# A change to a kernel

A Trainium2 kernel in Tile for eight cores. Each change is traced through the code before it is run; then its result is given, and at the end why.

## The inputs

From the reference program:

~~~python
kernel_name = 'mk_macaron_d1_jaxref_r4_4761e6'
_drawn_inputs = setup_float32
def setup_float32(seed: int=0):
    np.random.seed(seed)
    _w = jnp.asarray
    def _L0_attn_setup():
        import jax, jax.numpy as jnp
        import numpy as np
        H = 256
        B_SZ = 4
        L = 512
        key = jax.random.key(0)
        ks = jax.random.split(key, 7)
        s_in = 1.0 / np.sqrt(H)
        x = jax.random.normal(ks[0], (B_SZ, L, H), dtype=jnp.float32)
        W_proj = jax.random.uniform(ks[1], (4 * H, H), minval=-s_in, maxval=s_in, dtype=jnp.float32)
        W_delta = jax.random.uniform(ks[2], (H, H), minval=-s_in, maxval=s_in, dtype=jnp.float32)
        b_delta = jax.random.uniform(ks[3], (H,), minval=-s_in, maxval=s_in, dtype=jnp.float32)
        A = 0.02 * jax.random.normal(ks[4], (1, 1, H), dtype=jnp.float32)
        Bp = 0.02 * jax.random.normal(ks[5], (1, H, 1), dtype=jnp.float32)
        D = jnp.ones((1,), dtype=jnp.float32)
        return {'x': x, 'W_proj': W_proj, 'A': A, 'Bp': Bp, 'D': D, 'W_delta': W_delta, 'b_delta': b_delta}
    _L0_attn_in = _L0_attn_setup()
    def _L0_ffn_setup():
        import math
        import jax, jax.numpy as jnp
        import numpy as np
        CAPACITY_FACTOR = 1.25
        key = jax.random.key(0)
        ks = jax.random.split(key, 5)
        B, S, H, F, E = (4, 1024, 256, 256, 32)
        scale_in = 1.0 / math.sqrt(H)
        scale_mid = 1.0 / math.sqrt(F)
        return {'x': jax.random.normal(ks[0], (B, S, H), dtype=jnp.float32), 'w_router': jax.random.normal(ks[1], (H, E), dtype=jnp.float32) * scale_in, 'w_gate': jax.random.normal(ks[2], (E, H, F), dtype=jnp.float32) * scale_in, 'w_up': jax.random.normal(ks[3], (E, H, F), dtype=jnp.float32) * scale_in, 'w_down': jax.random.normal(ks[4], (E, F, H), dtype=jnp.float32) * scale_mid}
    _L0_ffn_in = _L0_ffn_setup()
    _d = {'L0_attn_x': _L0_attn_in['x'], 'L0_attn_W_proj': _L0_attn_in['W_proj'], 'L0_attn_A': _L0_attn_in['A'], 'L0_attn_Bp': _L0_attn_in['Bp'], 'L0_attn_D': _L0_attn_in['D'], 'L0_attn_W_delta': _L0_attn_in['W_delta'], 'L0_attn_b_delta': _L0_attn_in['b_delta'], 'L0_ffn_w_router': _L0_ffn_in['w_router'], 'L0_ffn_w_gate': _L0_ffn_in['w_gate'], 'L0_ffn_w_up': _L0_ffn_in['w_up'], 'L0_ffn_w_down': _L0_ffn_in['w_down']}
    _x0 = _d['L0_attn_x']
    _d['L0_attn_x'] = jax.random.normal(jax.random.fold_in(jax.random.key(0), 1), (8, 2048, 256), dtype=_x0.dtype)
    del _x0
    return _d
def setup_float32(seed=0):
    import zlib
    import numpy as np
    out = dict(_drawn_inputs(seed))
    spreads = {}
    factors = {}
    for name, (base, spread) in spreads.items():
        noise = np.random.default_rng([zlib.crc32(name.encode()), seed]).standard_normal(out[name].shape)
        drawn = base * np.exp(spread * noise) if base else spread * noise
        out[name] = jnp.asarray(drawn.astype(out[name].dtype))
    for name, factor in factors.items():
        out[name] = (out[name] * factor).astype(out[name].dtype)
    return out
def setup_inputs():
    return {k: jnp.asarray(v).astype(jnp.bfloat16) for k, v in setup_float32(0).items()}
~~~

## The kernel

This version passes the check below. Lines that stand in the diff are not repeated here, as marked.

~~~python
# ... lines 1 to 3 stand in the diff
    PhysicalAddress,
    get_dma_mask_from_physical,
    logical_to_physical_core_id,
)
dt = mybir.dt
AF = mybir.ActivationFunctionType
ALU = mybir.AluOpType
AX = mybir.AxisListType
P, H, E, NT, L = 128, 256, 32, 16, 2048
# ... lines 13 to 18 stand in the diff
def input_shard_spec():
    return {"L0_attn_x": (("core_a", "core_b", "hbm"), None, None)}
class K:
    pass
def load_consts(k):
    nc, cp = k.nc, k.cp
    ident = np.eye(P, dtype=np.float32)
    tri = np.triu(np.ones((P, P), np.float32), 1)
    rev = np.tile((E - np.arange(E)).astype(np.float32), (P, 1))
    pidx = np.arange(P, dtype=np.float32)[:, None]
    oio = np.tile(np.arange(OV, dtype=np.float32), (P, 1))
    eio = np.tile(np.arange(E, dtype=np.float32), (P, 1))
    packed = np.concatenate([ident, tri, rev, pidx, oio, eio], 1)
    c = nc.inline_tensor(np.ascontiguousarray(packed), "kconst")
    ct = cp.tile([P, packed.shape[1]], F32, name="ct")
    nc.scalar.dma_start(out=ct[:], in_=c[:, :])
    k.identf = ct[:, 0:P]
    k.rev = ct[:, 2 * P : 2 * P + E]
    k.pidx = ct[:, 2 * P + E : 2 * P + E + 1]
    q = 2 * P + E + 1
    k.oio = ct[:, q : q + OV]
    k.eio = ct[:, q + OV : q + OV + E]
    k.ident = cp.tile([P, P], BF, name="ident")
    nc.vector.tensor_copy(k.ident[:], ct[:, 0:P])
    k.tri = cp.tile([P, P], BF, name="tri")
    nc.vector.tensor_copy(k.tri[:], ct[:, P : 2 * P])
    k.ones = cp.tile([P, 512], BF, name="ones")
    nc.vector.memset(k.ones[:], 1.0)
    k.zero = cp.tile([P, E], BF, name="zero")
    nc.vector.memset(k.zero[:], 0.0)
    k.nhalf = cp.tile([P, GT], F32, name="nhalf")
    nc.vector.memset(k.nhalf[:], -0.5)
    before = np.zeros((8, P, 8), np.float32)
    for r in range(8):
        before[r, :, :r] = 1.0
    btab = nc.inline_tensor(before, "kbefore")
    k.before = cp.tile([P, 8], F32, name="before")
    pid = nc.sync.partition_id()
    nc.sync.dma_start(
        out=k.before[:],
        in_=btab[bass.ds(pid, 1), :, :].rearrange("a p r -> (a p) r"),
    )
    wr = cp.tile([P, 2, E], BF, name="wr")
    nc.scalar.dma_start(
        out=wr[:], in_=k.ins["L0_ffn_w_router"].rearrange("(k p) e -> p k e", p=P)
    )
    k.wr = wr
def load_expert_weights(k):
    nc = k.nc
    W = k.W
    for q in range(8):
        es = slice(4 * q, 4 * q + 4)
        for kk in range(2):
            rows = slice(kk * P, (kk + 1) * P)
            for s, name in ((2 * kk, "L0_ffn_w_gate"), (2 * kk + 1, "L0_ffn_w_up"), (4 + kk, "L0_ffn_w_down")):
                nc.sync.dma_start(
# ... lines 75 to 100 stand in the diff
    for kk in range(2):
        for j in range(GT):
            nc.tensor.transpose(tp[:, kk, j, :], src[:, g * GT + j, kk * P : (kk + 1) * P], k.ident[:])
# ... lines 104 to 110 stand in the diff
    for j in range(GT):
        for kk in range(2):
            nc.tensor.matmul(
                lg[:, j, :], lhsT=xnT[:, kk, j * P : (j + 1) * P], rhs=k.wr[:, kk, :], start=kk == 0, stop=kk == 1
            )
    ts = slice(g * GT, (g + 1) * GT)
    mx = sp.tile([P, GT], F32, name="mx")
    nc.vector.tensor_reduce(mx[:], lg[:], AX.X, ALU.max)
    nc.vector.tensor_tensor(f.ds[:, ts, :], lg[:], mx[:].unsqueeze(2).to_broadcast([P, GT, E]), ALU.subtract)
    sc = sp.tile([P, GT, E], F32, name="sc")
    revb = k.rev.unsqueeze(1).to_broadcast([P, GT, E])
    nc.vector.scalar_tensor_tensor(sc[:], f.ds[:, ts, :], 0.0, revb, ALU.is_equal, ALU.mult)
    nc.vector.tensor_reduce(f.fi[:, ts], sc[:], AX.X, ALU.max)
    nc.vector.tensor_tensor(
        f.oh[:, ts, :], revb, f.fi[:, ts].unsqueeze(2).to_broadcast([P, GT, E]), ALU.is_equal
    )
    rk = k.pp.tile([P, GT, E], F32, name="pC")
    oh = f.oh
    t0 = g * GT
    nc.tensor.matmul(
        rk[:].rearrange("p j e -> p (j e)"),
        lhsT=k.tri[:],
        rhs=oh[:, ts, :].rearrange("p j e -> p (j e)"),
        start=True,
        stop=False,
    )
    for j in range(1, GT):
        for jj in range(j):
            nc.tensor.matmul(
                rk[:, j, :],
                lhsT=k.ones[:, 0:P],
                rhs=oh[:, t0 + jj, :],
                start=False,
                stop=False,
                skip_group_check=True,
            )
    nc.tensor.matmul(
        rk[:],
        lhsT=k.ones[:, 0:P],
        rhs=f.run[:].unsqueeze(1).to_broadcast([P, GT, E]),
        start=False,
        stop=True,
    )
    part = sp.tile([P, E], BF, name="part")
    with nc.allow_low_precision(reason="counts up to 16 are exact in bf16"):
        nc.vector.tensor_reduce(part[:], oh[:, ts, :].rearrange("p j e -> p e j"), AX.X, ALU.add)
    run = sp.tile([P, E], BF, name="run")
    nc.vector.tensor_tensor(run[:], f.run[:], part[:], ALU.add)
    f.run = run
    rs = sp.tile([P, GT, E], F32, name="rs")
    nc.vector.tensor_tensor(rs[:], rk[:], oh[:, ts, :], ALU.mult)
    nc.vector.tensor_reduce(f.rank[:, ts], rs[:], AX.X, ALU.add)
    row = sp.tile([P, GT], F32, name="row")
    nc.vector.scalar_tensor_tensor(row[:], f.fi[:, ts], -float(L), f.rank[:, ts], ALU.mult, ALU.add)
    ri = sp.tile([P, GT], I32, name="ri")
    nc.vector.tensor_scalar(ri[:], row[:], float(E * L), None, ALU.add)
    for j in range(GT):
        sc_i = nc.gpsimd.indirect_dma_start(
            out=f.xbuf[:, :],
            out_offset=bass.IndirectOffsetOnAxis(ap=ri[:, j : j + 1], axis=0),
            in_=f.xn[:, t0 + j, :],
            in_offset=None,
        )
# ... lines 174 to 189 stand in the diff
    prv = sp.tile([P, 8, E], F32, name="prv")
    nc.vector.tensor_tensor(prv[:], every[:], k.before[:].unsqueeze(2).to_broadcast([P, 8, E]), ALU.mult)
    prior = sp.tile([P, E], F32, name="prior")
    nc.vector.tensor_reduce(prior[:], prv[:].rearrange("p r e -> p e r"), AX.X, ALU.add)
    room = sp.tile([P, E], F32, name="room")
    nc.vector.tensor_scalar(room[:], prior[:], -1.0, float(CAP), ALU.mult, ALU.add)
    na = sp.tile([P, E], F32, name=f"na{f.i}")
    nc.vector.scalar_tensor_tensor(na[:], room[:], 0.0, cnt[:], ALU.max, ALU.min)
    c1 = sp.tile([P, E], I32, name="c1")
# ... lines 199 to 213 stand in the diff
        nc.vector.tensor_tensor(sel[:], ohf[:], v[:].unsqueeze(1).to_broadcast([P, NT, E]), ALU.mult)
# ... lines 215 to 237 stand in the diff
    nc.vector.tensor_reduce(se[:], ex[:], AX.X, ALU.add)
    gt = sp.tile([P, NT], F32, name="gt")
# ... lines 240 to 278 stand in the diff
            tp = k.pp.tile([P, 2, 2, P], BF, name="pA")
            for b in range(2):
                for kk in range(2):
                    nc.tensor.transpose(tp[:, kk, b, :], xb[:, 2 * hf + b, kk * P : (kk + 1) * P], k.ident[:])
            xT = sp.tile([P, 2, 2, P], BF, name="xT")
            nc.vector.tensor_copy(xT[:], tp[:])
            gp = k.pp.tile([P, 2, 2, P], F32, name="pB")
            up = k.pp.tile([P, 2, 2, P], F32, name="pC")
            for dst, s in ((gp, 0), (up, 1)):
                for b in range(2):
                    for j in range(2):
                        for kk in range(2):
                            nc.tensor.matmul(
                                dst[:, b, j, :],
                                lhsT=W[:, e0 + b, 2 * kk + s, j * P : (j + 1) * P],
                                rhs=xT[:, kk, b, :],
                                start=kk == 0,
                                stop=kk == 1,
                            )
            si = sp.tile([P, 2, 2, P], BF, name="si")
            nc.scalar.activation(si[:], gp[:], AF.Silu)
            hT = sp.tile([P, 2, 2, P], BF, name="hT")
            nc.vector.tensor_tensor(hT[:], up[:], si[:], ALU.mult)
            yp = k.pp.tile([P, 2, H], F32, name="pD")
            for b in range(2):
                for j in range(2):
                    nc.tensor.matmul(
# ... lines 306 to 321 stand in the diff
        xb = sp.tile([P, H], BF, name="xb")
        nc.gpsimd.indirect_dma_start(
            out=xb[:],
            out_offset=None,
            in_=f.xbuf[:, :],
            in_offset=bass.IndirectOffsetOnAxis(ap=f.orow[:, o : o + 1], axis=0),
        )
        tp = k.pp.tile([P, 2, P], BF, name="pA")
        for kk in range(2):
            nc.tensor.transpose(tp[:, kk, :], xb[:, kk * P : (kk + 1) * P], k.ident[:])
        xT = sp.tile([P, 2, P], BF, name="xT")
        nc.vector.tensor_copy(xT[:], tp[:])
        gu = k.pp.tile([P, 2, H], F32, name="pB")
        for kk in range(2):
            nc.tensor.matmul(
                gu[:],
                lhsT=xT[:, kk, :],
                rhs=W[:, bass.ds(ev, 1), 2 * kk : 2 * kk + 2, :].rearrange("p a c f -> p (a c) f"),
                start=kk == 0,
                stop=kk == 1,
            )
        si = sp.tile([P, H], BF, name="si")
        nc.scalar.activation(si[:], gu[:, 0, :], AF.Silu)
        hh = sp.tile([P, H], BF, name="hho")
        nc.vector.tensor_tensor(hh[:], gu[:, 1, :], si[:], ALU.mult)
        tp2 = k.pp.tile([P, 2, P], BF, name="pA")
        for kk in range(2):
            nc.tensor.transpose(tp2[:, kk, :], hh[:, kk * P : (kk + 1) * P], k.ident[:])
        hT = sp.tile([P, 2, P], BF, name="hT")
        nc.scalar.copy(hT[:], tp2[:])
        yp = k.pp.tile([P, H], F32, name="pD")
        for j in range(2):
            nc.tensor.matmul(
                yp[:],
                lhsT=hT[:, j, :],
                rhs=W[:, bass.ds(ev, 1), 4 + j, :].rearrange("p a f -> p (a f)"),
                start=j == 0,
                stop=j == 1,
# ... lines 360 to 366 stand in the diff
        t = g * GT + j
        yg = sp.tile([P, H], BF, name="yg")
        nc.gpsimd.indirect_dma_start(
            out=yg[:],
            out_offset=None,
            in_=f.ybuf[:, :],
            in_offset=bass.IndirectOffsetOnAxis(ap=f.slot[:, t : t + 1], axis=0),
        )
        nc.vector.scalar_tensor_tensor(
            dst(t), yg[:], f.gate[:, t : t + 1], f.base[:, t, :], ALU.mult, ALU.add
        )
def attn_weights(k):
    nc, sp, cp, ins = k.nc, k.sp, k.cp, k.ins
    wp = ins["L0_attn_W_proj"]
    wall = sp.tile([P, 6, H], BF, name="wall")
    for i, r0 in enumerate((0, 512, 768)):
        nc.scalar.dma_start(
            out=wall[:, 2 * i : 2 * i + 2, :], in_=wp[r0 : r0 + H, :].rearrange("(c p) h -> p c h", p=P)
        )
    wd = sp.tile([P, 2, H], BF, name="wd")
    nc.scalar.dma_start(out=wd[:], in_=ins["L0_attn_W_delta"].rearrange("(c p) h -> p c h", p=P))
    vecs = sp.tile([P, 3, 2], BF, name="vecs")
    with nc.allow_non_contiguous_dma(reason="256-element vectors"):
        nc.scalar.dma_start(out=vecs[:, 0, :], in_=ins["L0_attn_A"].rearrange("a b (c p) -> p (a b c)", p=P))
        nc.scalar.dma_start(out=vecs[:, 1, :], in_=ins["L0_attn_Bp"].rearrange("a (c p) b -> p (a b c)", p=P))
        nc.scalar.dma_start(out=vecs[:, 2, :], in_=ins["L0_attn_b_delta"].rearrange("(c p) -> p c", p=P))
        dv = sp.tile([P, 1], BF, name="dv")
        nc.scalar.dma_start(out=dv[:], in_=ins["L0_attn_D"][:].unsqueeze(0).to_broadcast([P, 1]))
    k.vec = cp.tile([P, 3, 2], F32, name="vec")
    nc.vector.tensor_copy(k.vec[:], vecs[:])
    dvf = sp.tile([P, 1], F32, name="dvf")
    nc.vector.tensor_copy(dvf[:], dv[:])
    def tr(src):
        tp = k.pp.tile([P, 2, H], BF, name="pA")
        for c in range(2):
            for kk in range(2):
                nc.tensor.transpose(tp[:, kk, c * P : (c + 1) * P], src[:, c, kk * P : (kk + 1) * P], k.ident[:])
        return tp
    tp = tr(wd)
    wdT = sp.tile([P, 2, H], BF, name="wdT")
    nc.vector.tensor_copy(wdT[:], tp[:])
    tp = tr(wall[:, 2:4, :])
    k.wcT = cp.tile([P, 2, H], F32, name="wcT")
    nc.vector.tensor_copy(k.wcT[:], tp[:])
    k.wc = cp.tile([P, 2, H], BF, name="wc")
    nc.vector.tensor_copy(k.wc[:], wall[:, 2:4, :])
    tp = tr(wall[:, 4:6, :])
    k.wrT = cp.tile([P, 2, H], BF, name="wrT")
    nc.vector.tensor_scalar(k.wrT[:], tp[:], dvf[:], None, ALU.mult)
    wf = k.pp.tile([P, 2, H], F32, name="pB")
    for kk in range(2):
        for m in range(2):
            nc.tensor.matmul(
                wf[:, kk, :], lhsT=wall[:, m, kk * P : (kk + 1) * P], rhs=wdT[:, m, :], start=m == 0, stop=m == 1
            )
    k.wfT = cp.tile([P, 2, H], BF, name="wfT")
    nc.vector.tensor_copy(k.wfT[:], wf[:])
def attn_front_group(k, a, g):
    nc, sp = k.nc, k.sp
    layernorm_group(k, k.res, g, a.xl)
    transpose_group(k, a.xl, g, a.xlT[:, :, g * 512 : (g + 1) * 512])
    for c in range(2):
        for j in range(GT):
            t = g * GT + j
            nc.tensor.matmul(
                a.G[c][:, 0 : H + 1],
                lhsT=a.xl[:, t, c * P : (c + 1) * P],
                rhs=a.xl[:, t, 0 : H + 1],
                start=t == 0,
                stop=t == NT - 1,
            )
    for c in range(2):
        z = k.pp.tile([P, 512], F32, name="pB")
        for kk in range(2):
            nc.tensor.matmul(
                z[:],
                lhsT=k.wfT[:, kk, c * P : (c + 1) * P],
                rhs=a.xlT[:, kk, g * 512 : (g + 1) * 512],
                start=kk == 0,
                stop=kk == 1,
            )
# ... lines 448 to 461 stand in the diff
                a.dl[:, c, hf * 1024 : (hf + 1) * 1024],
                AF.Exp,
                scale=k.vec[:, 0, c : c + 1],
            )
    s = sp.tile([P, 2], F32, name="ssum")
    uc = sp.tile([P, 2], F32, name="uc")
    junk = sp.tile([P, H], F32, name="junk")
    for c in range(2):
        nc.vector.tensor_copy(s[:, c : c + 1], a.G[c][:, H : H + 1])
    for c in range(2):
        nc.vector.scalar_tensor_tensor(
            junk[:], a.G[c][:, 0:H], 1.0, k.wc[:, c, :], ALU.mult, ALU.mult, accum_out=uc[:, c : c + 1]
        )
    cp_ = k.pp.tile([P, 2], F32, name="pD")
    for c in range(2):
        for kk in range(2):
            nc.tensor.matmul(
                cp_[:, c : c + 1],
                lhsT=k.wcT[:, kk, c * P : (c + 1) * P],
                rhs=s[:, kk : kk + 1],
                start=kk == 0,
                stop=kk == 1,
            )
    sc = sp.tile([P, 2, 2], F32, name="scal")
    nc.vector.tensor_tensor(sc[:, 0, :], uc[:], k.vec[:, 1, :], ALU.mult)
    nc.vector.tensor_tensor(sc[:, 1, :], cp_[:], k.vec[:, 1, :], ALU.mult)
    a.dg = sp.tile([P, 2, 2, P], BF, name="dg")
    for w in range(2):
        for c in range(2):
            nc.vector.tensor_scalar(a.dg[:, w, c, :], k.identf, sc[:, w, c : c + 1], None, ALU.mult)
def attn_out_tile(k, a, t):
    nc = k.nc
    o = k.pp.tile([P, H], F32, name="pD")
    cols = slice(t * P, (t + 1) * P)
    nc.tensor.matmul(o[:], lhsT=a.xlT[:, 0, cols], rhs=k.wrT[:, 0, :], start=True, stop=False)
    for c in range(2):
        hc = slice(c * P, (c + 1) * P)
        for w, src in enumerate((a.ex, a.cs)):
            nc.tensor.matmul(
                o[:, hc], lhsT=src[:, c, cols], rhs=a.dg[:, w, c, :], start=False, stop=False, skip_group_check=True
            )
    nc.tensor.matmul(
        o[:], lhsT=a.xlT[:, 1, cols], rhs=k.wrT[:, 1, :], start=False, stop=True
    )
# ... lines 506 to 515 stand in the diff
    f.fi = sp.tile([P, NT], F32, name="fi")
    f.rank = sp.tile([P, NT], F32, name="rank")
    f.run = k.zero
    f.xbuf, f.ybuf = k.xbuf, k.ybuf
    return f
def kernel(tc, ins, outs):
    nc = tc.nc
    k = K()
    k.nc, k.tc, k.ins = nc, tc, ins
    out = outs[0]
    with (
        tc.sbuf_pool(name="const", bufs=1) as cp,
        tc.sbuf_pool(name="work", bufs=1) as sp1,
        tc.sbuf_pool(name="rot", bufs=2) as sp2,
        tc.tile_pool(name="psum", bufs=2, space=bass.MemoryType.PSUM) as pp,
    ):
# ... lines 532 to 538 stand in the diff
        k.cp, k.sp, k.pp = cp, SP(), pp
        x = sp1.tile([P, NT, H], BF, name="x")
        xsrc = ins["L0_attn_x"][0].rearrange("(t p) h -> p t h", p=P)
        for g in range(NG):
            nc.sync.dma_start(out=x[:, g * GT : (g + 1) * GT, :], in_=xsrc[:, g * GT : (g + 1) * GT, :])
        k.xbuf = nc.dram_tensor("xbuf", [E * L, H], BF)
        k.ybuf = nc.dram_tensor("ybuf", [(E + OV) * P, H], BF)
        load_consts(k)
# ... lines 547 to 583 stand in the diff
            ffn_combine_group(k, f3, g, lambda t: ot[:, t, :])
        NODES = 256
        with tc.collective(replica_groups=[list(range(8))], shared_outs=[t[:, :, :] for t in gath], sems=NG) as cc:
            for arm in tc.SwitchCoreId([ET.Pool], n=NODES):
                me = arm.logical % 8
                first = arm.logical - me
                phys = [logical_to_physical_core_id(first + r, arm.node_id_4, trn_type="TRN2") for r in range(8)]
                masks = [get_dma_mask_from_physical(phys[r], phys[0]) for r in range(8)]
                if me == 0:
                    cc.wait_entry_barrier(synchronizes=[t[:, :, :] for t in gath])
                    for g in range(NG):
                        cc.wait_inc(cc.sems[g], sum(popcount(m) for m in masks[1:]), acquire=[gath[g][:, :, :]])
                else:
                    pa = PhysicalAddress.from_phys(phys[0])
                    for g in range(NG):
                        cc.remote_dma(
                            out_ap=gath[g][me - 1].rearrange("(t p) h -> p t h", p=P),
                            in_ap=ot[:, g * GT : (g + 1) * GT, :],
                            remote_sem=cc.sems[g],
                            pid=pa.pnc,
                            routing_id=pa.rid,
                            dma_engine_mask=masks[me],
                        )
        pid = nc.partition_id()
        with tc.If(pid == 0):
            for g in range(NG):
                rows = slice(g * GT * P, (g + 1) * GT * P)
                nc.scalar.dma_start(
                    out=out[0, rows, :].rearrange("(t p) h -> p t h", p=P), in_=ot[:, g * GT : (g + 1) * GT, :]
                )
                nc.sync.dma_start(out=out[1:8, rows, :], in_=gath[g][:, :, :])
~~~

## The check

Each version is built for the chip and then run in the instruction-level simulator with its race detector on. The run must end, and the outputs must be finite and agree with the reference within bounds. A version can fail by a data race, a semaphore race, a deadlock, NaN or inf, wrong values, a read of memory that it has not written, or a refusal by the build. The simulator fills memory that was never written with NaN and refuses most reads of bytes that still belong to an earlier tile. Tile gives a tile its slot at its first write; tiles of one tag take their slots in the order in which the code first writes them, while other ready work may be reordered; a deadlock over slots is found when the kernel is built.

## Change 1, to the kernel above

~~~diff
--- before.py
+++ after.py
@@ -1,3 +1,4 @@
+import contextlib
 import numpy as np
 from concourse import mybir, bass
 from concourse.libnrt import (
@@ -13,6 +14,7 @@
 NG, GT = 4, 4
 CAP = 640
 OV = 15
+NB = 48
 EPS = 1e-5
 F32, BF, I32 = dt.float32, dt.bfloat16, dt.int32
 ET = mybir.EngineType
@@ -75,26 +77,41 @@
                     out=W[:, es, s, :],
                     in_=k.ins[name][es, rows, :].rearrange("e p f -> p e f"),
                 )
-def layernorm_group(k, src, g, dst):
+def layernorm_group(k, src, g, dst, base=None):
     nc, sp = k.nc, k.sp
     st = sp.tile([P, GT, 6], F32, name="ln_st")
     mv = sp.tile([P, GT, 2], F32, name="ln_mv")
     for j in range(GT):
         nc.vector.bn_stats(st[:, j, :], src[:, g * GT + j, :])
         nc.vector.bn_aggr(mv[:, j, :], st[:, j, :])
-    ve = sp.tile([P, GT], F32, name="ln_ve")
-    nc.vector.tensor_scalar(ve[:], mv[:, :, 1], EPS, None, ALU.add)
     rstd = sp.tile([P, GT], F32, name="ln_rstd")
-    nc.gpsimd.tensor_tensor(rstd[:], ve[:], k.nhalf[:], ALU.pow)
+    nc.vector.tensor_scalar(rstd[:], mv[:, :, 1], EPS, -0.5, ALU.add, ALU.pow)
+    nb = sp.tile([P, GT], F32, name="ln_nb")
+    nc.vector.scalar_tensor_tensor(nb[:], mv[:, :, 0], -1.0, rstd[:], ALU.mult, ALU.mult)
     for j in range(GT):
-        nc.vector.tensor_scalar(
+        nc.scalar.activation(
             dst[:, g * GT + j, 0:H],
             src[:, g * GT + j, :],
-            mv[:, j, 0:1],
-            rstd[:, j : j + 1],
-            ALU.subtract,
-            ALU.mult,
-        )
+            AF.Identity,
+            bias=nb[:, j : j + 1],
+            scale=rstd[:, j : j + 1],
+        )
+    if base is None:
+        return
+    hs = sp.tile([P, GT], F32, name="ln_hs")
+    nc.vector.tensor_scalar(hs[:], rstd[:], 0.5, 1.0, ALU.mult, ALU.add)
+    hb = sp.tile([P, GT], F32, name="ln_hb")
+    nc.vector.tensor_scalar(hb[:], nb[:], 0.5, None, ALU.mult)
+    def finish():
+        for j in range(GT):
+            nc.scalar.activation(
+                base[:, g * GT + j, :],
+                src[:, g * GT + j, :],
+                AF.Identity,
+                bias=hb[:, j : j + 1],
+                scale=hs[:, j : j + 1],
+            )
+    return finish
 def transpose_group(k, src, g, dst):
     nc = k.nc
     tp = k.pp.tile([P, 2, GT, P], BF, name="pA")
@@ -104,7 +121,7 @@
     nc.scalar.copy(dst, tp[:].rearrange("p k j t -> p k (j t)"))
 def ffn_front_group(k, f, g):
     nc, sp = k.nc, k.sp
-    layernorm_group(k, f.src, g, f.xn)
+    finish = layernorm_group(k, f.src, g, f.xn, f.base)
     xnT = sp.tile([P, 2, GT * P], BF, name="xnT")
     transpose_group(k, f.xn, g, xnT[:])
     lg = k.pp.tile([P, GT, E], F32, name="pB")
@@ -174,16 +191,14 @@
         key = f"scatter{f.i}"
         k.tc.declare_no_dep(sc_i.ins, group=key, reason="each token has a row of its own")
         k.tc.add_to_no_dep_group(key, sc_i.ins)
-    nc.vector.scalar_tensor_tensor(
-        f.base[:, ts, :], f.xn[:, ts, :], 0.5, f.src[:, ts, :], ALU.mult, ALU.add
-    )
+    finish()
 def ffn_counts(k, f):
     nc, sp = k.nc, k.sp
     cps = k.pp.tile([P, E], F32, name="pB")
     nc.tensor.matmul(cps[:], lhsT=k.ones[:, 0:P], rhs=f.run[:], start=True, stop=True)
     cnt = sp.tile([P, E], F32, name="cnt")
     nc.vector.tensor_copy(cnt[:], cps[:])
-    every = sp.tile([P, 8, E], F32, name=f"every{f.i}")
+    every = sp.tile([P, 8, E], F32, name="every")
     with k.tc.collective(replica_groups=[list(range(8))], shared_outs=[every[:]], sems=1) as cc:
         inc = cc.remote_dma_broadcast_einops(every[:], cnt[:], remote_sem=cc.sems[0], repeat="R p e -> S p R e")
         cc.wait_inc(cc.sems[0], inc, acquire=[every[:]])
@@ -199,15 +214,58 @@
     nc.vector.tensor_scalar(c1[:], na[:], 127.0, None, ALU.add)
     c2 = sp.tile([P, E], I32, name="c2")
     nc.vector.tensor_scalar(c2[:], c1[:], 7, None, ALU.arith_shift_right)
-    ov = sp.tile([P, E], F32, name="ov")
-    nc.vector.tensor_scalar(ov[:], c2[:], -1.0, 0.0, ALU.add, ALU.max)
-    cum = sp.tile([P, E], F32, name=f"cum{f.i}")
-    nc.vector.tensor_tensor_scan(cum[:], k.ones[:, 0:E], ov[:], 0.0, ALU.mult, ALU.add)
-    obase = sp.tile([P, E], F32, name=f"obase{f.i}")
-    nc.vector.tensor_tensor(obase[:], cum[:], ov[:], ALU.subtract)
-    tot = sp.tile([P, 1], I32, name=f"tot{f.i}")
-    nc.vector.tensor_copy(tot[:], cum[:, E - 1 : E])
-    f.na, f.cum, f.obase, f.tot = na, cum, obase, tot
+    nb = sp.tile([P, E], F32, name="nb")
+    nc.vector.tensor_scalar(nb[:], c2[:], -float(f.skip), 0.0, ALU.add, ALU.max)
+    cum = sp.tile([P, E], F32, name="cum")
+    nc.vector.tensor_tensor_scan(cum[:], k.ones[:, 0:E], nb[:], 0.0, ALU.mult, ALU.add)
+    bb = sp.tile([P, E], F32, name="bb")
+    nc.vector.tensor_tensor(bb[:], cum[:], nb[:], ALU.subtract)
+    f.tot = sp.tile([P, 1], I32, name=f"tot{f.i}")
+    nc.vector.tensor_copy(f.tot[:], cum[:, E - 1 : E])
+    def col(name):
+        return sp.tile([P, 1], F32, name=name)
+    done, eo, bo, no = sp.tile([P, E], F32, name="done"), col("eo"), col("bo"), col("no")
+    nc.vector.scalar_tensor_tensor(done[:], cum[:], k.pidx, k.ones[:, 0:E], ALU.is_le, ALU.mult, accum_out=eo[:])
+    dm = sp.tile([P, E], F32, name="dm")
+    nc.vector.scalar_tensor_tensor(dm[:], done[:], 1.0, nb[:], ALU.mult, ALU.mult, accum_out=bo[:])
+    dn = sp.tile([P, E], F32, name="dn")
+    nc.vector.scalar_tensor_tensor(dn[:], k.eio, eo[:], na[:], ALU.is_equal, ALU.mult, accum_out=no[:])
+    jo = col("jo")
+    nc.vector.tensor_scalar(jo[:], k.pidx, bo[:], float(f.skip), ALU.subtract, ALU.add)
+    vals = sp.tile([P, 3], F32, name="vals")
+    nc.vector.scalar_tensor_tensor(vals[:, 0:1], eo[:], float(E), eo[:], ALU.is_lt, ALU.mult)
+    nc.vector.scalar_tensor_tensor(vals[:, 1:2], eo[:], float(E), jo[:], ALU.is_lt, ALU.mult)
+    lm = col("lm")
+    nc.vector.scalar_tensor_tensor(lm[:], vals[:, 1:2], -float(P), no[:], ALU.mult, ALU.add)
+    lm2 = col("lm2")
+    nc.vector.tensor_scalar(lm2[:], lm[:], -1.0, 0.0, ALU.add, ALU.max)
+    nc.vector.tensor_scalar(vals[:, 2:3], lm2[:], 127.0, None, ALU.min)
+    dgv = sp.tile([P, 3, NB], BF, name="dgv")
+    nc.vector.tensor_tensor(
+        dgv[:],
+        k.ident[:, 0:NB].unsqueeze(1).to_broadcast([P, 3, NB]),
+        vals[:].unsqueeze(2).to_broadcast([P, 3, NB]),
+        ALU.mult,
+    )
+    mp = k.pp.tile([P, 3, NB], F32, name="pB")
+    nc.tensor.matmul(
+        mp[:].rearrange("p a o -> p (a o)"),
+        lhsT=k.ones[:, 0:P],
+        rhs=dgv[:].rearrange("p a o -> p (a o)"),
+        start=True,
+        stop=True,
+    )
+    f.oe = sp.tile([P, NB], I32, name=f"oe{f.i}")
+    nc.vector.tensor_copy(f.oe[:], mp[:, 0, :])
+    i1 = sp.tile([P, NB], F32, name="i1")
+    nc.vector.tensor_scalar(i1[:], mp[:, 2, :], k.pidx, None, ALU.min)
+    i2 = sp.tile([P, NB], F32, name="i2")
+    nc.vector.scalar_tensor_tensor(i2[:], mp[:, 1, :], float(P), i1[:], ALU.mult, ALU.add)
+    f.orow = sp.tile([P, NB], I32, name=f"orow{f.i}")
+    nc.vector.scalar_tensor_tensor(f.orow[:], mp[:, 0, :], float(L), i2[:], ALU.mult, ALU.add)
+    f.na, f.bb = na, bb
+def ffn_slots(k, f):
+    nc, sp = k.nc, k.sp
     ohf = f.oh
     def pick(v, name):
         sel = sp.tile([P, NT, E], F32, name="sel")
@@ -215,23 +273,24 @@
         o = sp.tile([P, NT], F32, name=name)
         nc.vector.tensor_reduce(o[:], sel[:], AX.X, ALU.add)
         return o
-    nt = pick(na, "nt")
-    ob = pick(obase, "ob")
+    nt = pick(f.na, "nt")
+    ob = pick(f.bb, "ob")
     acc = sp.tile([P, NT], F32, name="acc")
     nc.vector.tensor_tensor(acc[:], f.rank[:], nt[:], ALU.is_lt)
-    first = sp.tile([P, NT], F32, name="first")
-    nc.vector.tensor_scalar(first[:], f.rank[:], float(P), None, ALU.is_lt)
-    a = sp.tile([P, NT], F32, name="sa")
-    nc.vector.tensor_scalar(a[:], f.fi[:], -float(P), float(P * E), ALU.mult, ALU.add)
     b = sp.tile([P, NT], F32, name="sb")
-    nc.vector.tensor_scalar(b[:], ob[:], float(P), float(P * (E - 1)), ALU.mult, ALU.add)
-    d = sp.tile([P, NT], F32, name="sd")
-    nc.vector.tensor_tensor(d[:], a[:], b[:], ALU.subtract)
-    nc.vector.tensor_tensor(d[:], d[:], first[:], ALU.mult)
-    nc.vector.tensor_tensor(d[:], d[:], b[:], ALU.add)
-    nc.vector.tensor_tensor(d[:], d[:], f.rank[:], ALU.add)
+    nc.vector.tensor_scalar(b[:], ob[:], float(P), float(P * (E - 1) * f.skip), ALU.mult, ALU.add)
+    if f.skip:
+        first = sp.tile([P, NT], F32, name="first")
+        nc.vector.tensor_scalar(first[:], f.rank[:], float(P), None, ALU.is_lt)
+        a = sp.tile([P, NT], F32, name="sa")
+        nc.vector.tensor_scalar(a[:], f.fi[:], -float(P), float(P * E), ALU.mult, ALU.add)
+        d = sp.tile([P, NT], F32, name="sd")
+        nc.vector.tensor_tensor(d[:], a[:], b[:], ALU.subtract)
+        nc.vector.tensor_tensor(d[:], d[:], first[:], ALU.mult)
+        nc.vector.tensor_tensor(b[:], d[:], b[:], ALU.add)
+    nc.vector.tensor_tensor(b[:], b[:], f.rank[:], ALU.add)
     f.slot = sp.tile([P, NT], I32, name=f"slot{f.i}")
-    nc.vector.tensor_tensor(f.slot[:], d[:], acc[:], ALU.mult)
+    nc.vector.tensor_tensor(f.slot[:], b[:], acc[:], ALU.mult)
     ex = sp.tile([P, NT, E], F32, name="sel")
     nc.scalar.activation(ex[:], f.ds[:], AF.Exp)
     se = sp.tile([P, NT], F32, name="se")
@@ -240,39 +299,13 @@
     nc.vector.reciprocal(gt[:], se[:])
     f.gate = sp.tile([P, NT], F32, name=f"gate{f.i}")
     nc.vector.scalar_tensor_tensor(f.gate[:], acc[:], 0.5, gt[:], ALU.mult, ALU.mult)
-def overflow_map(k, f):
-    nc, sp = k.nc, k.sp
-    oio = k.oio.unsqueeze(2).to_broadcast([P, OV, E])
-    hit = sp.tile([P, OV, E], F32, name="sel")
-    nc.vector.tensor_tensor(hit[:], f.cum[:].unsqueeze(1).to_broadcast([P, OV, E]), oio, ALU.is_gt)
-    h2 = sp.tile([P, OV, E], F32, name="wall")
-    nc.vector.tensor_tensor(h2[:], f.obase[:].unsqueeze(1).to_broadcast([P, OV, E]), oio, ALU.is_le)
-    nc.vector.tensor_tensor(hit[:], hit[:], h2[:], ALU.mult)
-    def pick(v, name):
-        nc.vector.tensor_tensor(h2[:], hit[:], v.unsqueeze(1).to_broadcast([P, OV, E]), ALU.mult)
-        o = sp.tile([P, OV], F32, name=name)
-        nc.vector.tensor_reduce(o[:], h2[:], AX.X, ALU.add)
-        return o
-    eo = pick(k.eio, "eo")
-    no = pick(f.na[:], "no")
-    bo = pick(f.obase[:], "bo")
-    f.oe = sp.tile([P, OV], I32, name="oe")
-    nc.vector.tensor_copy(f.oe[:], eo[:])
-    jr = sp.tile([P, OV], F32, name="jr")
-    nc.vector.tensor_tensor(jr[:], k.oio, bo[:], ALU.subtract)
-    nc.vector.tensor_scalar(jr[:], jr[:], float(P), float(P), ALU.mult, ALU.add)
-    nc.vector.tensor_scalar(jr[:], jr[:], k.pidx, None, ALU.add)
-    nc.vector.tensor_scalar(no[:], no[:], -1.0, 0.0, ALU.add, ALU.max)
-    nc.vector.tensor_tensor(jr[:], jr[:], no[:], ALU.min)
-    f.orow = sp.tile([P, OV], I32, name="orow")
-    nc.vector.scalar_tensor_tensor(f.orow[:], eo[:], float(L), jr[:], ALU.mult, ALU.add)
 def ffn_experts(k, f):
     nc, sp, W = k.nc, k.sp, k.W
     xrows = f.xbuf[:, :].rearrange("(e r) h -> r e h", r=L)
     yrows = f.ybuf[:, :].rearrange("(b p) h -> p b h", p=P)
     for q in range(8):
         xb = sp.tile([P, 4, H], BF, name="xb")
-        nc.sync.dma_start(out=xb[:], in_=xrows[0:P, 4 * q : 4 * q + 4, :])
+        nc.scalar.dma_start(out=xb[:], in_=xrows[0:P, 4 * q : 4 * q + 4, :])
         yo = sp.tile([P, 4, H], BF, name="yo")
         for hf in range(2):
             e0 = 4 * q + 2 * hf
@@ -306,16 +339,20 @@
                         yp[:, b, :], lhsT=hT[:, b, j, :], rhs=W[:, e0 + b, 4 + j, :], start=j == 0, stop=j == 1
                     )
             nc.scalar.copy(yo[:, 2 * hf : 2 * hf + 2, :], yp[:])
-        nc.scalar.dma_start(out=yrows[:, 4 * q : 4 * q + 4, :], in_=yo[:])
-def ffn_overflow(k, f):
-    n = k.nc.values_load(f.tot[0:1, 0:1], min_val=0, max_val=OV)
-    with k.tc.If(n > 0):
-        overflow_map(k, f)
-        for o in range(4):
-            overflow_block(k, f, o)
-        with k.tc.If(n > 4):
-            for o in range(4, OV):
+        nc.gpsimd.dma_start(out=yrows[:, 4 * q : 4 * q + 4, :], in_=yo[:])
+def ffn_blocks(k, f, limits):
+    n = None
+    stack = contextlib.ExitStack()
+    with stack:
+        lo = 0
+        for hi in limits:
+            if lo or f.skip:
+                if n is None:
+                    n = k.nc.values_load(f.tot[0:1, 0:1], min_val=0, max_val=E + OV)
+                stack.enter_context(k.tc.If(n > lo))
+            for o in range(lo, hi):
                 overflow_block(k, f, o)
+            lo = hi
 def overflow_block(k, f, o):
         nc, sp, W = k.nc, k.sp, k.W
         ev = nc.tensor.value_load(f.oe[0:1, o : o + 1], min_val=0, max_val=E - 1)
@@ -360,7 +397,7 @@
             )
         yo = sp.tile([P, H], BF, name="yo")
         nc.vector.tensor_copy(yo[:], yp[:])
-        nc.scalar.dma_start(out=f.ybuf[(E + o) * P : (E + o + 1) * P, :], in_=yo[:])
+        nc.scalar.dma_start(out=f.ybuf[(E * f.skip + o) * P : (E * f.skip + o + 1) * P, :], in_=yo[:])
 def ffn_combine_group(k, f, g, dst):
     nc, sp = k.nc, k.sp
     for j in range(GT):
@@ -448,14 +485,22 @@
         nc.scalar.activation(
             a.dl[:, c, g * 512 : (g + 1) * 512], z[:], AF.Softplus, bias=k.vec[:, 2, c : c + 1]
         )
+        last = a.last[c]
+        cs = sp.tile([P, 512], F32, name="csf")
+        nc.vector.tensor_tensor_scan(
+            cs[:],
+            k.ones[:, 0:512],
+            a.dl[:, c, g * 512 : (g + 1) * 512],
+            0.0 if last is None else last,
+            ALU.mult,
+            ALU.add,
+        )
+        a.last[c] = cs[:, 511:512]
+        nc.gpsimd.tensor_copy(a.cs[:, c, g * 512 : (g + 1) * 512], cs[:])
 def attn_middle(k, a):
     nc, sp = k.nc, k.sp
     a.ex = sp.tile([P, 2, L], BF, name="x")
-    a.cs = sp.tile([P, 2, L], BF, name="cs")
     for c in range(2):
-        nc.vector.tensor_tensor_scan(
-            a.cs[:, c, :], k.ones[:, 0:1].to_broadcast([P, L]), a.dl[:, c, :], 0.0, ALU.mult, ALU.add
-        )
         for hf in range(2):
             nc.scalar.activation(
                 a.ex[:, c, hf * 1024 : (hf + 1) * 1024],
@@ -506,10 +551,10 @@
     nc.vector.tensor_tensor(k.res[:, t, :], o[:], k.res[:, t, :], ALU.add)
 def popcount(m):
     return bin(m).count("1")
-def make_ffn(k, i, src, base):
+def make_ffn(k, i, skip, src, base):
     f = K()
     nc, sp = k.nc, k.sp
-    f.i, f.src, f.base = i, src, base
+    f.i, f.skip, f.src, f.base = i, skip, src, base
     f.xn = sp.tile([P, NT, H], BF, name="xn")
     f.ds = sp.tile([P, NT, E], F32, name="ds")
     f.oh = sp.tile([P, NT, E], BF, name="oh")
@@ -532,7 +577,7 @@
         class SP:
             rot = {
                 "xb", "yo", "xT", "si", "hT", "xbo", "xTo", "sio", "hho", "hTo", "yoo", "yg",
-                "ln_st", "ln_mv", "ln_ve", "ln_rstd", "mx", "sc", "part", "run", "rs", "row", "ri",
+                "csf", "ln_st", "ln_nb", "ln_hs", "ln_hb", "ln_mv", "ln_ve", "ln_rstd", "mx", "sc", "part", "run", "rs", "row", "ri",
             }
             def tile(self, shape, dtype, name):
                 return (sp2 if name in self.rot else sp1).tile(shape, dtype, name=name)
@@ -547,37 +592,40 @@
         zt = sp1.tile([P, 8, H], BF, name="xl")
         nc.vector.memset(zt[:], 0.0)
         for q in range(4):
-            nc.scalar.dma_start(
+            nc.sync.dma_start(
                 out=k.xbuf[:, :].rearrange("(e r) h -> r e h", r=L)[0:P, 8 * q : 8 * q + 8, :], in_=zt[:]
             )
         k.W = cp.tile([P, E, 6, H], BF, name="W")
         k.res = sp1.tile([P, NT, H], F32, name="res")
-        f1 = make_ffn(k, 1, x, k.res)
+        f1 = make_ffn(k, 1, 1, x, k.res)
         for g in range(NG):
             ffn_front_group(k, f1, g)
         load_expert_weights(k)
         ffn_counts(k, f1)
         attn_weights(k)
         ffn_experts(k, f1)
-        ffn_overflow(k, f1)
+        ffn_slots(k, f1)
+        ffn_blocks(k, f1, (4, OV))
         a = K()
         a.xl = sp1.tile([P, NT, H + 2], BF, name="xl")
         nc.vector.memset(a.xl[:, :, H : H + 2], 1.0)
         a.xlT = sp1.tile([P, 2, L], BF, name="xlT")
         a.dl = sp1.tile([P, 2, L], BF, name="dl")
+        a.cs = sp1.tile([P, 2, L], BF, name="cs")
+        a.last = [None, None]
         a.G = [k.pp.tile([P, 512], F32, name="pC") for _ in range(2)]
         for g in range(NG):
             ffn_combine_group(k, f1, g, lambda t: k.res[:, t, :])
             attn_front_group(k, a, g)
         attn_middle(k, a)
-        f3 = make_ffn(k, 3, k.res, k.res)
+        f3 = make_ffn(k, 3, 0, k.res, k.res)
         for g in range(NG):
             for j in range(GT):
                 attn_out_tile(k, a, g * GT + j)
             ffn_front_group(k, f3, g)
         ffn_counts(k, f3)
-        ffn_experts(k, f3)
-        ffn_overflow(k, f3)
+        ffn_blocks(k, f3, (8, 16, E + OV))
+        ffn_slots(k, f3)
         ot = sp1.tile([P, NT, H], BF, name="xl")
         gath = [nc.dram_tensor(f"gath{g}", [7, GT * P, H], BF) for g in range(NG)]
         for g in range(NG):
~~~

### Trace

1. Hunks in order.
 - Imports and `NB = 48`.
 - `layernorm_group`: pow moves to VectorE; normalisation moves to `nc.scalar.activation` with `ln_nb`. A closure `finish` writes `base` from `ln_hs` and `ln_hb`.
 - `ffn_front_group`: calls `finish()` where the base multiply-add stood.
 - `ffn_counts`: `every{f.i}` becomes `every`. A block map (`nb`, `cum`, `bb`, `done`, `vals`, `dgv`, PSUM `pB`, `oe`, `orow`) replaces `overflow_map`.
 - `ffn_slots`: split off, with `f.skip`.
 - `ffn_experts`: DMA queues change.
 - `ffn_blocks`: nested Ifs over `limits`.
 - `overflow_block`: output row becomes `E * f.skip + o`.
 - `attn_front_group`: chunked scan through `csf`, carry in `a.last[c]`, GpSimd copy to `a.cs`.
 - `attn_middle`: whole-length scan removed.
 - `SP.rot`: gains `csf`, `ln_nb`, `ln_hs`, `ln_hb`.
 - Main: zeroing moves to sync; order of slots and blocks changes; `a.cs` and `a.last` are made early.

2. Layernorm. `nb = mean * -1 * rstd`, and the activation computes `rstd*x + nb`, which equals `(x-mean)*rstd`. `finish` computes `(1+0.5*rstd)*x + 0.5*nb`, equal to `x + 0.5*xn`, the old base. For f3 `src` and `base` are both `k.res`, so the activation writes in place, element on element. The statistics and the first activation read `src` earlier in program order, and Tile orders the overwrite behind them. Both scale and bias are fp32 `[P,1]` operands in SBUF, which ScalarE accepts. In attention `base` is None, so the function returns before `ln_hs`. Values agree.

3. Rotating layernorm tags. `ln_hs` and `ln_hb` have two slots, and each group's tiles are last read in that group's `finish()`. Group 2 needs group 0's slots, and group 0's `finish` depends on nothing of group 2. No cycle here.

4. Could `every` be overwritten by a peer's second broadcast? The tile is named in `shared_outs=[every[:]]` and `acquire=[every[:]]`. The second tile takes the single slot after `prv` has read the first. How the collective's readiness is signalled to peers is not in the printed lines; nothing printed shows a fault, and no verdict is built on it.

5. Block map numbers. `done` counts `cum <= pidx`, so partition p obtains its expert index in `eo`; past the end it is 32. Then `eo < 32` gates `vals` to 0. `bo` sums `nb` over finished experts, and `jo = p - bo + skip` is the block index inside the expert. With f1 the first overflow block has jo=1, matching `first = rank < P` served by `ffn_experts`. `vals` entries are at most 127, exact in bf16. The matmul of ones by diagonal values broadcasts column o to all partitions. `mp` takes 3*48*4 = 576 bytes, within one bank. `mp[:, 2]` limits `pidx`, so rows stay below the accepted count. f3 uses blocks up to E+OV = 47, which is within NB and within `ybuf`'s 47*128 rows.

6. `ffn_slots`. For skip=1, b = 128*ob + 128*31; rank 128 of an expert gives 128*(32+ob), the row block `E + o`. For skip=0, b = 128*ob + rank, matching row block o. Unaccepted tokens go to row 0 with gate 0, and f1's expert pass wrote row 0 before. Finite throughout.

7. Chunked scan. The scan stands inside `for c in range(2)`, with `cs = sp.tile([P, 512], F32, name="csf")`. `csf` is in `rot`, so it comes from `sp2`, opened as `tc.sbuf_pool(name="rot", bufs=2)`; all tiles of that name share two slots. Run by hand:
 - g=0, c=0: tile T0 takes slot 0; initial 0.0; `a.last[0] = T0[:, 511:512]`.
 - g=0, c=1: tile T1 takes slot 1; `a.last[1] = T1[:, 511:512]`.
 - g=1, c=0: tile T2 is first written by the scan whose initial operand is `a.last[0]`, so this instruction reads T0.

8. Is there a slot for T2? T0 can be released only after its last accessor. Its accessors are its scan, the GpSimd copy and the T2 scan itself, through `0.0 if last is None else last`. T1's last accessor is the g=1, c=1 scan, which writes T3. Tiles of one tag are first written in code order, so T3 follows T2. Hence T2 waits for T0's slot, which waits for the instruction that writes T2, and T1's slot waits for a scan behind T2. No third slot exists. Neither slot can ever be freed: a cycle.

9. Does anything break it? `a.last[c]` is a view into the `csf` tile; no line copies column 511 to another tile that the scan reads. The GpSimd copy goes to `a.cs`, which the scan does not read. With one chain per tag, two slots would have sufficed, since T1 would be free of carries when T2 is written; the two interleaved chains over c hold both slots. Reordering other ready work cannot help, as T0's slot waits for the instruction that writes T2 itself and T1's slot for a scan behind it.

10. Remaining places. PSUM `pC` is held by both `a.G` tiles through the attention front, and the printed attention code there uses `pA` and `pB` only. GpSimd's `tensor_copy` touches SBUF only, legal for it. `a.cs` takes the space `cs` had before; `csf` adds 4096 bytes per partition against removed `overflow_map` tiles. The total cannot be formed from the printed lines.

11. Weighing: the arithmetic of the reworked routing holds. The slot cycle on `csf` at g=1, c=0 is met on every schedule, since the scan that writes T2 itself reads T0, and T1's slot waits for a scan behind T2. The forecast is a deadlock over slots, found while the kernel is built.

Verdict before the run: it deadlocks (chance of passing: 4 in 100).

### Result

The version was refused by the build.

~~~text
ValueError: Not enough space for pool "rot" with 22.9375 kb per partition, max_allocated=0 in MemoryType.SB. There was 19.25 kb per partition left
Pool allocated at kernel.py:636
~~~

## Trying a fix

Pool "rot" needs 22.9375 kb per partition; 19.25 kb is left after the earlier pools. Counting the printed tiles with 32-byte padding gives 11744 bytes per buffer, twice that with bufs=2: exactly 22.9375 kb. The new `csf`, 512 fp32 values twice, is 4 kb of it; the shortfall is 3.6875 kb. Removing that tag leaves 18.9375 kb. `xb` has the same 2048 bytes, two slots, and no printed use during the attention front, so the scan can borrow it. The build stopped before slots were assigned, so the cycle of steps 7 to 9 still stands: `a.last[c]` keeps both slots held. The repair must also copy column 511 into a small tile per c. That costs 64 bytes and keeps the fp32 carry.

~~~diff
--- before.py
+++ after.py
@@ -487,5 +487,5 @@
         )
         last = a.last[c]
-        cs = sp.tile([P, 512], F32, name="csf")
+        cs = sp.tile([P, 512], F32, name="xb")
         nc.vector.tensor_tensor_scan(
             cs[:],
@@ -496,5 +496,7 @@
             ALU.add,
         )
-        a.last[c] = cs[:, 511:512]
+        carry = sp.tile([P, 1], F32, name=f"carry{c}")
+        nc.vector.tensor_copy(carry[:], cs[:, 511:512])
+        a.last[c] = carry[:]
         nc.gpsimd.tensor_copy(a.cs[:, c, g * 512 : (g + 1) * 512], cs[:])
 def attn_middle(k, a):
~~~

"rot" falls to 18.9375 kb, and the carries reduce the room from 19.25 to 19.1875 kb, leaving 0.25 kb. Each scan tile is now released after its two copies. Each old carry is last read by the next scan, which precedes the write of the new one, so neither tag has a cycle. The remaining risk is a fault hidden by the refusal, chiefly the single-slot `every` in both exchanges or the new block map; the values of the scan should hold. Chance of passing: 80 in 100.

The patched version stopped with an error in the simulator.

~~~text
concourse.bass_interp.WorkerFailure: Worker process crashed during simulation: 1 (exit code 1), 2 (exit code 1), 3 (exit code 1), 4 (exit code 1), 5 (exit code 1), 8 (exit code 1)
Worker 1 raised NotImplementedError: DVE TensorScalarPtr wait:S[DVE_88]>=15 out=[dt.float32@ln_rstd_152_set:[[4, 128], [1, 4]]] in=[dt.float32@ln_mv_143_set+1:[[8, 128], [2, 4]], 0.00001, -0.5] op0=AluOpType.add reverse0=False op1=AluOpType.pow reverse1=False apply_transpose=False is_tensor_scalar_addr=False is_scalar_tensor_tensor=False is_tensor_tensor_scan=False negate_second_output=False  update:S[DVE_88]++1 layer=timed_kernel: pow has no VectorE implementation on trn2 (neuron-cc rejects it); use GpSimd
(The other workers' errors are in this exception's `raised`, and on stderr.)
~~~

### A second try, on top of the first

The first try's cause held: the pools now fit, the build finds no slot deadlock, and a fault that the refusal hid shows. The simulator stops at a VectorE instruction that writes `ln_rstd`: `mv[:, :, 1]` with add 0.00001, then pow -0.5. The message says that pow has no VectorE implementation on trn2 and names GpSimd. Change 1 fused the add of `EPS` and the pow into one `nc.vector.tensor_scalar`, replacing a VectorE add into `ln_ve` and a GpSimd pow with `k.nhalf`. Step 2 passed over the engine. The repair can return only the pow to GpSimd; `k.nhalf` is still built. All layernorms share this function, and no other printed line uses `ALU.pow`, so this one place serves.

~~~diff
--- before.py
+++ after.py
@@ -86,5 +86,7 @@
         nc.vector.bn_aggr(mv[:, j, :], st[:, j, :])
     rstd = sp.tile([P, GT], F32, name="ln_rstd")
-    nc.vector.tensor_scalar(rstd[:], mv[:, :, 1], EPS, -0.5, ALU.add, ALU.pow)
+    ve = sp.tile([P, GT], F32, name="ln_ve")
+    nc.vector.tensor_scalar(ve[:], mv[:, :, 1], EPS, None, ALU.add)
+    nc.gpsimd.tensor_tensor(rstd[:], ve[:], k.nhalf[:], ALU.pow)
     nb = sp.tile([P, GT], F32, name="ln_nb")
     nc.vector.scalar_tensor_tensor(nb[:], mv[:, :, 0], -1.0, rstd[:], ALU.mult, ALU.mult)
~~~

The add stays on VectorE and the pow has the form that the starting kernel ran. `ln_ve` is no longer in `rot`, so it takes one 32-byte slot in the work pool, out of 0.25 kb spare. Each group's pow reads it before the next add writes it, without a cycle. The run stopped in an early layernorm, so the new block map, both exchanges through `every` and the chunked scan remain untested; by hand their arithmetic holds. Chance of passing: 81 in 100.

The patched version passed the check.

The run confirms that space, slots and pow are mended together; no run tested a hunk alone, and nothing ran on a chip. The patch cures these faults and gives up the fused VectorE pow. "`ln_ve` is no longer in `rot`" is false: it is listed there, so it takes two 32-byte slots in that pool. "must also copy column 511" is too strong: a double-buffered tag per `c` also breaks the cycle. The `csf` entry in `rot` is now unused.

## Why change 1 failed

The first message reports a broken space rule: for each tag a pool reserves the rounded size of its largest tile times its buffer count, and all of it must fit in what the pools before it leave. The starting kernel had no scan tile in `rot`; its scan wrote the bf16 result in the work pool directly.

The second rule comes from the simulator: an ALU operation must be one that the chosen engine implements. The starting kernel kept the power on GpSimd and only the add on VectorE.

On a chip. The build refuses this version, so no program exists and nothing reaches a chip.

The trace in hindsight. Step 10 went wrong. It set `csf` "adds 4096 bytes per partition against removed `overflow_map` tiles" and stopped at "The total cannot be formed".

Those removed tiles offer no such offset. `hit` and `h2` only borrowed the tags `sel` and `wall`, which larger tiles still size. The others were a few `[P, OV]` tiles of 60 bytes, in the `work` pool. The sum of `rot` alone would have shown 4.125 KiB of growth (`csf` and the new `ln_` tags, less `ln_ve`), a reason to add up the other pools before forecasting. Step 10 was also wrong that the total cannot be formed: the kernel and the diff together print the shape of every tile. The `const` and `work` pools come to about 189 KiB per partition, and with the 22.9375 KiB of `rot` that exceeds the roughly 208 KiB that the Trainium skill's page on SBUF gives as usable.

Step 1 noted that "pow moves to VectorE", and step 2 checked its values but not whether that engine has the operation.

The slot cycle of steps 7 to 9 was ranked as certain, yet the space refusal was met first. No run shows the cycle itself, but the reasoning from the slot rule is sound, and the patched version does not have it. Step 9's aside on a single chain gives the wrong reason: there the scan into T2 would read T1, and the slot that comes free is T0's, whose last scan reader is the one into T1.

To carry over. When a change adds a tag to an SBUF pool or enlarges one, multiply its rounded bytes by the buffer count and add up the pools. A removed tile counts as an offset only if it was the largest of its tag. When an operation moves to another engine, check that the engine has it.
